# A change to a kernel

A Trainium2 kernel in raw Bass. Each change is traced through the code before it is run; then its result is given, and at the end why.

## The inputs

From the reference program:

~~~python
kernel_name = 'mk_macaron_d1_jaxref_r8_9a9d88'
~~~

The reference program's inputs, by name, type and shape:

~~~text
L0_attn_X: float32 [16, 256, 256]
L0_attn_Wq: float32 [256, 512]
L0_attn_Wk: float32 [256, 256]
L0_attn_Wv: float32 [256, 256]
L0_attn_Wo: float32 [512, 256]
L0_ffn_w_norm: float32 [256]
L0_ffn_w_router: float32 [256, 32]
L0_ffn_w_gate: float32 [32, 256, 176]
L0_ffn_w_up: float32 [32, 256, 176]
L0_ffn_w_down: float32 [32, 176, 256]
L0_ffn_sw_gate: float32 [256, 704]
L0_ffn_sw_up: float32 [256, 704]
L0_ffn_sw_down: float32 [704, 256]
L0_ffn_w_shared_gate: float32 [256, 1]
~~~

## The kernel

This version passes the check below. Parts that the changes do not touch are left out, as marked.

~~~python
from contextlib import ExitStack
import numpy as np
import concourse.bass as bass
from concourse import mybir
P = 128
F32 = mybir.dt.float32
F32R = mybir.dt.float32r
BF16 = mybir.dt.bfloat16
I32 = mybir.dt.int32
U32 = mybir.dt.uint32
ALU = mybir.AluOpType
ACT = mybir.ActivationFunctionType
AX = mybir.AxisListType
SEQS, SEQ, C = 16, 256, 256
T = SEQS * SEQ
KC = C // P
HEADS, KV_HEADS, HD = 16, 8, 32
REP = HEADS // KV_HEADS
E, TOPK, FE = 32, 4, 176
# ... lines 20 to 22 left out
BLK = 512
NB = T // BLK
TJ = BLK // P
MT = 6
LAST = FS - 5 * P
GU = 2 * MT - 1
RW = E + 2
# ... lines 30 to 38 left out
ZW = C + E
TILES = T // P
# ... lines 41 to 43 left out
def at_least(engine, sem, value):
    if isinstance(value, int) and value <= 0:
        return
    engine.wait_ge(sem, value)
# ... lines 48 to 50 left out
def split_matmul(nc, out, w_hi, w_lo, x_hi, x_lo, first, last):
    nc.tensor.matmul(out, w_hi, x_hi, start=first, stop=False)
    nc.tensor.matmul(out, w_lo, x_hi, start=False, stop=False)
    return nc.tensor.matmul(out, w_hi, x_lo, start=False, stop=last)
class SharedWeights:
    def __init__(self, nc, m, ins, sb, sem):
# ... lines 57 to 59 left out
        self.down = sb("raw_down", [P, MT, C], F32)
# ... lines 61 to 67 left out
        for c in range(GU):
# ... lines 69 to 72 left out
            else:
                for half, src in enumerate((g, u)):
                    at = slice(half * LAST, (half + 1) * LAST)
                    self.gu_splits.append((m.gu_hi[:, :, c, at], m.gu_lo[:, :, c, at], src[:, :, mt * P:FS]))
# ... lines 77 to 83 left out
    def load_rest(self, sp):
# ... lines 85 to 87 left out
        for at in (slice(0, LAST), slice(LAST, P)):
            sp.dma_start(self.down[at, MT - 1, :], self.ins["sw_down"][(MT - 1) * P:FS, :]).then_inc(self.down_loaded, 16)
    def high_gate_up(self, act):
        act.wait_ge(self.gu_loaded, 32)
        for hi, lo, raw in self.gu_splits:
            act.copy(hi, raw).then_inc(self.hi_made, 1)
# ... lines 94 to 96 left out
    def low_gate_up(self, dve):
        for n, (hi, lo, raw) in enumerate(self.gu_splits):
            dve.wait_ge(self.hi_made, n + 1)
            dve.tensor_tensor(lo, raw, hi.bitcast(F32), ALU.subtract).then_inc(self.lo_made, 1)
    def low_down(self, dve):
        dve.wait_ge(self.down_hi_made, 1)
        for hi, lo, raw in self.down_splits:
            dve.tensor_tensor(lo, raw, hi.bitcast(F32), ALU.subtract).then_inc(self.lo_made, 1)
        dve.tensor_copy(self.m.down_lo[LAST:P, MT - 1, :], self.m.zeros[LAST:P, 0:C]).then_inc(self.lo_made, 1)
class AttentionWeights:
# ... lines 107 to 139 left out
    def high_part(self, act, n):
# ... lines 141 to 143 left out
        act.copy(hi, raw).then_inc(self.hi_made, 1)
    def low_part(self, dve, n):
        hi, lo, raw = self.splits[n]
        dve.wait_ge(self.hi_made, n + 1)
        dve.tensor_tensor(lo, raw, hi.bitcast(F32), ALU.subtract)
class Front:
    def __init__(self, nc, m, src, sb, sem):
        self.m, self.src = m, src
        self.x = sb("x", [P, 2, TJ, C], F32)
# ... lines 153 to 170 left out
    def load(self, sp, b, q):
        sp.dma_start(self.x[:, q], self.src[bass.ds(b * BLK, BLK), :].rearrange("(j p) c -> p j c", p=P)
# ... lines 173 to 180 left out
    def statistics(self, dve, b, q, n):
        dve.wait_ge(self.x_loaded[q], 16 * (n + 1))
        for j in range(TJ):
            ins = dve.bn_stats(self.stats[:, j, :], self.x[:, q, j, :])
        self.step(dve, ins, apart=True)
        for j in range(TJ):
            ins = dve.bn_aggr(self.moments[:, q, j, :], self.stats[:, j, :])
        self.step(dve, ins)
        var, var_in = self.moments[:, q, :, 1], self.var_in
        self.step(dve, dve.tensor_scalar(var_in[:, q, 0, :], var, LN_EPS, None, ALU.add))
        self.step(dve, dve.reciprocal(var_in[:, q, 1, :], var_in[:, q, 0, :]))
        self.step(dve, dve.tensor_tensor(var_in[:, q, 1, :], var_in[:, q, 1, :], var, ALU.mult))
        dve.tensor_scalar(var_in[:, q, 1, :], var_in[:, q, 1, :], RMS_EPS, None, ALU.add).then_inc(self.vars_ready, 1)
# ... lines 194 to 204 left out
def setup(nc, m, ins, front, weights, scratch):
    ctx = ExitStack()
    with ctx:
        def sem(name):
            return ctx.enter_context(nc.semaphore(name))
# ... lines 210 to 219 left out
        with nc.Block() as block:
# ... lines 221 to 240 left out
            def _(pool):
# ... lines 242 to 252 left out
                for g in range(4):
                    at = slice(g * TILES, (g + 1) * TILES)
                    pool.memset(m.earlier[at, at], 1.0).then_inc(made, 1)
# ... lines 256 to 264 left out
            def _(act):
                act.wait_ge(loaded, (3 + KC) * 16)
                act.copy(m.router_hi[:], raw_router).then_inc(hi_made, 1)
            @block.vector
            def _(dve):
# ... lines 270 to 278 left out
                dve.tensor_tensor(m.router_lo[:], raw_router, m.router_hi[:].bitcast(F32), ALU.subtract)
                front.statistics(dve, 0, 0, 0)
def ffn(nc, m, tag, acc, front, ins, attention_next=False):
    ctx = ExitStack()
    with ctx:
        def sb(name, shape, dt, scope=ctx):
            return scope.enter_context(nc.sbuf_tensor(f"{name}_{tag}", shape, dt))
# ... lines 286 to 288 left out
        def sem(name):
            signals.append(nc.alloc_semaphore(name=f"{name}_{tag}"))
            return signals[-1]
        ROUTES = ((0, 1, 2), (2, 3, 4), (4, 5, 6), (6, 7, None))
        MERGED = 4
# ... lines 294 to 302 left out
        base = sb("base", [P, HELD_X, TJ, C], F32)
        x_hi = sb("x_hi", [P, HELD_X, KC, BLK], F32R)
        x_lo = sb("x_lo", [P, HELD_X, KC, BLK], F32R)
        logitsT = sb("logitsT", [P, BLK], F32)
# ... lines 307 to 320 left out
        silu = sb("silu", [P, 2, BLK], F32)
        act_gu = sb("act_gu", [P, 2, BLK], F32)
        a_hi = sb("a_hi", [P, MT, BLK], F32R)
        a_lo = sb("a_lo", [P, MT - 1, BLK], F32R)
# ... lines 325 to 332 left out
        with ExitStack() as until_routed:
            z = sb("z", [P, 2, TJ, C], F32, until_routed)
            x_hi_fourth = sb("x_hi_fourth", [P, KC, BLK], F32R, until_routed)
            x_lo_fourth = sb("x_lo_fourth", [P, KC, BLK], F32R, until_routed)
            base_fourth = sb("base_fourth", [P, TJ, C], F32, until_routed)
# ... lines 338 to 350 left out
        y = sb("y", [P, HELD_Y, C], F32)
        w_gu = sb("w_gu", [P, HELD_W, 2, KC, FE], F32)
        w_down = sb("w_down", [FD, HELD_W, 2, C], F32)
        spare = w_gu[:].rearrange("p n a k f -> p (n a k f)")[:, 0:2 * TJ * C].rearrange("p (q j c) -> p q j c", q=2, j=TJ)
# ... lines 355 to 358 left out
        zT = [psum(f"zT{k}", [P, BLK]) for k in range(KC)]
        small = psum("small", [P, BLK])
# ... lines 361 to 363 left out
        gu = [psum(f"gu{n}", [P, BLK]) for n in range(3)]
        down = [psum(f"down{n}", [P, 2, C]) for n in range(2)]
# ... lines 366 to 368 left out
        y_ps = gu[2][:, 0:C]
# ... lines 370 to 399 left out
        out_ready = sem("out_ready")
# ... lines 401 to 414 left out
        y_ready = sem("y_ready")
        y_scaled = sem("y_scaled")
        added = sem("added")
        def block_rows(dram, b):
            return dram[b * BLK:(b + 1) * BLK, :].rearrange("(j p) c -> p j c", p=P)
        def held(b):
            return {MERGED - 1: HELD_X, NB - 1: HELD_X - 1}.get(b, b % HELD_X)
        def down_bank(b, j):
            if b < NB - 1:
                return down[j // 2][:, j % 2, :]
            return (down[0][:, 0, :], down[1][:, 0, :], gu[2][:, 0:C], small[:, 0:C])[j]
# ... lines 426 to 442 left out
        def _(sp):
# ... lines 444 to 451 left out
            def store_z(r):
                sp.wait_ge(z_ready, TJ * (r + 1))
                sp.dma_start(block_rows(m.z_rows, r)[:, :, 0:C], z[:, r % 2]).then_inc(z_stored[r % 2], 16)
            def store_probs(r):
                sp.wait_ge(probs_ready, r + 1)
                sp.dma_start(block_rows(m.z_rows, r)[:, :, C:ZW], probs[:, r % 2]).then_inc(probs_stored[r % 2], 16)
# ... lines 458 to 460 left out
            def store_out(b):
                if b < MERGED:
                    sp.wait_ge(out_ready, TJ * (b + 1))
# ... lines 464 to 466 left out
            def store_last(half):
                b, n = NB - 1, TJ // 2
                sp.wait_ge(out_ready, TJ * b + (half + 1) * n)
# ... lines 470 to 520 left out
            for e in range(HELD_W, E):
                sp.wait_ge(gu_done, e - HELD_W + 1)
                load_gate_up(e)
                sp.wait_ge(y_ready, e - HELD_W + 1)
# ... lines 525 to 585 left out
        def _(pe):
            def turn(r):
                pe.wait_ge(z_ready, TJ * (r + 1))
                at_least(pe, lT_taken, r)
                for k in range(KC):
                    for j in range(TJ):
                        last = nc.tensor.transpose(zT[k][:, j * P:(j + 1) * P], z[:, r % 2, j, k * P:(k + 1) * P], m.ident[:])
                    last.then_inc(zT_ready, 1)
            def router(r):
                pe.wait_ge(lo_ready, KC * (r + 1))
                h = held(r)
                for k in range(KC):
                    last = split_matmul(nc, zT[0][:], m.router_hi[:, k, :], m.router_lo[:, k, :], x_hi[h][:, k, :],
                                        x_lo[h][:, k, :], k == 0, k == KC - 1)
                last.then_inc(lT_ready, 1)
            def turn_logits(r):
                pe.wait_ge(lT_taken, r + 1)
                at_least(pe, counted, r)
                for j in range(TJ):
                    last = nc.tensor.transpose(logits[:, j, :], logitsT[0:RW, j * P:(j + 1) * P], m.ident[0:RW, 0:RW])
                last.then_inc(logits_ready, 1)
            def count(r):
                pe.wait_ge(chosen_ready, r + 1)
                for j in range(TJ):
                    at = slice(j * E, (j + 1) * E)
                    for k in range(TOPK):
                        last = nc.tensor.matmul(upto[at, :], chosen[:, j * TOPK + k, :], m.upto[:], start=k == 0,
                                                stop=k == TOPK - 1)
                last.then_inc(pos_ready, 1)
# ... lines 615 to 618 left out
            def find(r):
                pe.wait_ge(in_tile_ready, 1)
                at_least(pe, lists_ready, r if r > 4 else r - 1)
                for n in range(4):
                    g, e = divmod(r * 4 + n, E8)
                    at = slice(g * TILES, (g + 1) * TILES)
                    last = nc.tensor.matmul(listed(r)[:, n, :], in_tile[at, e, :], rank[at, e, :], start=True, stop=True)
                last.then_inc(listed_ready, 1)
            def gate_up(b, c, k):
                if k == 0:
                    if weights and b == 0:
                        pe.wait_ge(weights.lo_made, c + 1 if c < GU - 1 else weights.gu_total)
                    behind = 3 if b < MERGED else 2
                    if c < behind:
                        at_least(pe, prod_ready, MT * b)
                    elif (c - behind) % 2 == 0:
                        pe.wait_ge(silu_ready, b * MT + (c - behind) // 2 + 1)
                    else:
                        pe.wait_ge(prod_ready, b * MT + (c - behind) // 2 + 1)
                last = split_matmul(nc, gu_bank(b, c)[:], m.gu_hi[:, k, c, :], m.gu_lo[:, k, c, :],
                                    x_hi[held(b)][:, k, :], x_lo[held(b)][:, k, :], k == 0, k == KC - 1)
                if k == KC - 1:
                    last.then_inc(gu_ready, 1)
            def down_proj(b, j, mts):
                bank = down_bank(b, j)
                if mts[0] == 0:
                    if b < NB - 1:
                        at_least(pe, out_ready, TJ * (b - 1) + 2 * (j // 2 + 1))
                    else:
                        pe.wait_ge(out_ready, TJ * b)
# ... lines 649 to 652 left out
                at = slice(j * P, (j + 1) * P)
                for mt in mts:
                    if j == 0:
                        pe.wait_ge(a_lo_ready, b * MT + mt + 1)
                    if mt < MT - 1:
                        last = split_matmul(nc, bank, a_hi[:, mt, at], a_lo[:, mt, at], m.down_hi[:, mt, :],
                                            m.down_lo[:, mt, :], mt == 0, False)
                    else:
                        nc.tensor.matmul(bank, a_hi[:, mt, at], m.down_hi[:, mt, :], start=False, stop=False)
                        last = nc.tensor.matmul(bank, a_hi[:, mt, at], m.down_lo[:, mt, :], start=False, stop=True)
                if mts[-1] == MT - 1 and j % 2 == 1:
                    last.then_inc(down_ready, 1)
# ... lines 665 to 712 left out
            def turn_rows(e):
# ... lines 714 to 717 left out
                for k in range(KC):
                    last = nc.tensor.transpose(xT_ps[:, k, :], gathered_rows[:, n, k:C:KC], m.ident[:])
                last.then_inc(xT_ready, 1)
            def gate_up_expert(e):
# ... lines 722 to 725 left out
                for k in range(KC):
                    last = nc.tensor.matmul(gu_ps, xT[:, e % 2, k, :],
                                            w_gu[:, n, :, k, :],
                                            start=k == 0, stop=k == KC - 1)
                last.then_inc(gu_done, 1)
            def turn_products(e):
                pe.wait_ge(prod_done, e + 1)
                pe.wait_ge(xT_copied, min(e + 2, E))
                for k in range(2):
                    last = nc.tensor.transpose(prodT_ps[:, k, :], prod[:, e % 2, k:FE:2], m.ident[:])
                last.then_inc(prodT_ready, 1)
            def down_expert(e):
# ... lines 738 to 743 left out
                for k in range(2):
                    last = nc.tensor.matmul(y_ps, prodT[:, e % 2, k, :], w_down[:, n, k, :], start=k == 0, stop=k == 1)
                last.then_inc(y_ready, 1)
# ... lines 747 to 767 left out
        def _(act):
# ... lines 769 to 783 left out
            def take_logits(r):
                act.wait_ge(lT_ready, r + 1)
                at_least(act, logits_ready, r)
                nc.scalar.copy(logitsT[0:RW, :], zT[0][0:RW, :]).then_inc(lT_taken, 1)
# ... lines 788 to 802 left out
            def a_hi_part(b, mt):
# ... lines 804 to 806 left out
                nc.scalar.copy(a_hi[rows_, mt, :], act_gu[rows_, mt % 2, :]).then_inc(a_hi_ready, 1)
# ... lines 808 to 846 left out
            def scale(e):
                act.wait_ge(y_ready, e + 1)
                at_least(act, added, 16 * (e - HELD_Y + 1))
                nc.scalar.activation(y[:, e % HELD_Y, :], y_ps, ACT.Copy,
                                     scale=gathered_rows[:, e % HELD_ROWS, C + e:C + e + 1]).then_inc(y_scaled, 1)
# ... lines 852 to 872 left out
        def _(dve):
            def step(ins_, apart=False):
                front.step(dve, ins_, apart)
            def x_lo_parts(r):
                for k in range(KC):
                    dve.wait_ge(hi_ready, r * KC + k + 1)
                    dve.scalar_tensor_tensor(out=x_lo[held(r)][:, k, :], in0=zT[k][:], scalar=m.w_norm[:, k:k + 1],
                                             in1=x_hi[held(r)][:, k, :].bitcast(F32), op0=ALU.mult,
                                             op1=ALU.subtract).then_inc(lo_ready, 1)
            def statistics(r):
                if r < NB:
                    front.statistics(dve, r, r % 2, r // 2)
            def top_experts(r):
# ... lines 886 to 889 left out
                step(dve.tensor_tensor(d[:], logits[:, :, 0:E], row_max[:].unsqueeze(2).to_broadcast([P, TJ, E]),
                                       ALU.subtract))
# ... lines 892 to 959 left out
            def a_lo_part(b, mt):
                dve.wait_ge(a_hi_ready, b * MT + mt + 1)
                if mt < MT - 1:
                    dve.tensor_tensor(a_lo[:, mt, :], act_gu[:, mt % 2, :], a_hi[:, mt, :].bitcast(F32),
                                      ALU.subtract).then_inc(a_lo_ready, 1)
                else:
                    dve.tensor_tensor(a_hi[LAST:P, mt, :], act_gu[0:LAST, mt % 2, :], a_hi[0:LAST, mt, :].bitcast(F32),
                                      ALU.subtract).then_inc(a_lo_ready, 1)
            def outputs(b, half):
# ... lines 969 to 976 left out
                for j in (2 * half, 2 * half + 1):
                    if b < MERGED or b == NB - 1:
                        under = base[h] if b < MERGED else back[b - MERGED]
                        dve.scalar_tensor_tensor(out=base[h][:, j, :], in0=down_bank(b, j), scalar=half_gate[:, b, j:j + 1],
                                                 in1=under[:, j, :], op0=ALU.mult, op1=ALU.add).then_inc(out_ready, 1)
                    else:
                        dve.tensor_scalar(base[h][:, j, :], down_bank(b, j), half_gate[:, b, j:j + 1], None,
                                          ALU.mult).then_inc(out_ready, 1)
# ... lines 985 to 987 left out
            def slot(b, f, r, s):
# ... lines 989 to 993 left out
                if b == 0:
                    statistics(s)
# ... lines 996 to 1010 left out
                if s is not None:
                    statistics(s + 1)
# ... lines 1013 to 1016 left out
                if s is not None:
                    statistics(s + 2)
# ... lines 1019 to 1054 left out
            def copy_rows(e):
                dve.wait_ge(xT_ready, e + 1)
                at_least(dve, gu_done, e - 1)
                for k in range(KC):
                    last = dve.tensor_scalar(xT[:, e % 2, k, :], xT_ps[:, k, :], m.w_norm_pairs[:, k:k + 1], None,
                                             ALU.mult)
                last.then_inc(xT_copied, 1)
# ... lines 1062 to 1065 left out
            def copy_products(e):
                dve.wait_ge(prodT_ready, e + 1)
                at_least(dve, y_ready, e - 1)
                dve.tensor_copy(prodT[:, e % 2], prodT_ps).then_inc(prodT_copied, 1)
            statistics(1)
# ... lines 1071 to 1082 left out
                product_expert(e)
                for p in middle:
                    followup(p)
                copy_products(e)
                followup(last_piece)
                if e < 4:
                    list_experts(4 + e)
            for p in range(behind_experts, LAST_PIECE + 2):
                followup(p)
                n = p - SPLITS_FROM
                if attention_weights and 0 <= n < len(attention_weights.splits):
                    attention_weights.low_part(dve, n)
                if 0 <= p - COMBINE_FROM < COMBINED - MERGED:
                    combine(MERGED + p - COMBINE_FROM)
    nc.clear_and_free_semaphores(signals)
    nc.all_engine_barrier()
def attention(nc, m, src, dst, front):
    ctx = ExitStack()
    with ctx:
        def sb(name, shape, dt):
            return ctx.enter_context(nc.sbuf_tensor(f"{name}_at", shape, dt))
        def psum(name, shape):
            return ctx.enter_context(nc.psum_tensor(f"{name}_at", shape, F32))
        def sem(name):
            return ctx.enter_context(nc.semaphore(f"{name}_at"))
        QT = SEQ // P
        GROUPS = 2
        UNITS = GROUPS * QT
        PIECES = 3
# ... lines 1112 to 1118 stand in the diff
        stats = sb("stats", [P, QT, 6], F32)
        moments = sb("moments", [P, QT, 2], F32)
        var_in = sb("var_in", [P, QT], F32)
        rstd = sb("rstd", [P, QT], F32)
        back = sb("back", [P, QT], F32)
        shift = sb("shift", [P, QT], F32)
        aT_hi = sb("aT_hi", [P, KC, SEQ], F32R)
        aT_lo = sb("aT_lo", [P, KC, SEQ], F32R)
        turned = sb("turned", [P, PIECES, 2, SEQ], F32)
        by_cos = sb("by_cos", [P, PIECES, 2, SEQ], F32)
        by_sin = sb("by_sin", [P, PIECES, 2, SEQ], F32)
        roped = sb("roped", [P, 2, 6, SEQ], F32)
        v = sb("v", [P, 2, QT, C], F32)
        capped = sb("capped", [P, 2, JH, W], F32)
        probs = sb("probs", [P, UNITS, JH, W], F32)
        both = sb("both", [P, GROUPS, JH, REP, P], F32)
        pv_sb = sb("pv_sb", [P, GROUPS, W], F32)
        BLOCKS = W // HD
        den_T = sb("den_T", [P, BLOCKS, HD], F32)
# ... lines 1138 to 1143 stand in the diff
        pj = [psum(f"pj{n}", [P, 2, SEQ]) for n in range(2)]
        xn_loaded = [sem(f"xn_loaded{n}") for n in range(HELD)]
        stored = [sem(f"stored{n}") for n in range(HELD)]
        stat = sem("stat")
        marks = sem("marks")
        pool_marks = sem("pool_marks")
        var_ready = sem("var_ready")
        rstd_ready = sem("rstd_ready")
        shift_ready = sem("shift_ready")
        a_ready = sem("a_ready")
        aT_ready = sem("aT_ready")
        aT_hi_ready = sem("aT_hi_ready")
        aT_lo_ready = sem("aT_lo_ready")
        piece_ready = sem("piece_ready")
        turned_ready = sem("turned_ready")
        sin_done = sem("sin_done")
        roped_ready = sem("roped_ready")
        v_copied = sem("v_copied")
        scores_ready = sem("scores_ready")
        capped_ready = sem("capped_ready")
        exp_ready = sem("exp_ready")
        probs_ready = sem("probs_ready")
        pv_done = sem("pv_done")
        summed = sem("summed")
        den_done = sem("den_done")
        taken = sem("taken")
        den_taken = sem("den_taken")
# ... lines 1171 to 1176 stand in the diff
            return dram[bass.ds(b * SEQ, SEQ), :].rearrange("(t p) c -> p t c", p=P)
        block = ctx.enter_context(nc.Block())
        @block.sync
        def _(sp):
            def load_norm(b):
                q = b % HELD
                at_least(sp, stored[q], 16 * (b // HELD))
                sp.dma_start(xn[:, q], seq_rows(src, b)).then_inc(xn_loaded[q], 16)
            def store(b):
                sp.wait_ge(x2_ready, b + 1)
                sp.dma_start(seq_rows(dst, b), xn[:, b % HELD]).then_inc(stored[b % HELD], 16)
            for b in range(HELD):
# ... lines 1189 to 1195 stand in the diff
                store(b)
# ... lines 1197 to 1203 stand in the diff
                pe.wait_ge(a_ready, b + 1)
                at_least(pe, x2_ready, b - 2)
                at_least(pe, turned_ready, b * PIECES)
                for k in range(KC):
                    for t in range(QT):
                        last = nc.tensor.transpose(pj[0][:, k, t * P:(t + 1) * P], a[:, t, k * P:(k + 1) * P], m.ident[:])
                last.then_inc(aT_ready, 1)
            def project(b, q, n, halves=(0, 1)):
                bank = pj[PIECE_BANK[n]]
                if n == 0:
                    at_least(pe, v_copied, b)
                    pe.wait_ge(aT_lo_ready, b + 1)
                elif n >= 2:
                    pe.wait_ge(turned_ready, b * PIECES + (2 if n == 2 else 1))
                for c in halves:
                    for k in range(KC):
                        if n < PIECES:
                            chunk = 2 * ((n - 1) % PIECES) + c
                            last = split_matmul(nc, bank[:, c, :], m.qk_hi[:, k, chunk, :], m.qk_lo[:, k, chunk, :],
                                                aT_hi[:, k, :], aT_lo[:, k, :], k == 0, k == KC - 1)
                        else:
                            at = slice(c * P, (c + 1) * P)
                            last = split_matmul(nc, bank[:, c, :], aT_hi[:, k, at], aT_lo[:, k, at],
                                                m.v_hi[:, k, :], m.v_lo[:, k, :], k == 0, k == KC - 1)
                if halves[-1] == 1:
                    last.then_inc(piece_ready, 1)
            def score_unit(b, q, u):
                g, t = u // QT, u % QT
                at_least(pe, capped_ready, b * UNITS + u)
# ... lines 1233 to 1235 left out
                n = REP * (SEQ - t * P)
                for j in range(JH):
                    r = slice(j * HD, (j + 1) * HD)
                    last = nc.tensor.matmul(
                        scores[:, j, 0:n].rearrange("p (r s) -> p r s", r=REP), roped[r, q, 4 + g, keys],
                        roped[r, q, REP * g:REP * g + REP, t * P:SEQ], start=True, stop=True)
                last.then_inc(scores_ready, 1)
            def weighted_values(b, q, u):
                g, t = u // QT, u % QT
                pe.wait_ge(probs_ready, b * UNITS + u + 1)
                if t == 0:
                    at_least(pe, taken, b * GROUPS + g)
                n = REP * (SEQ - t * P)
                for j in range(JH):
                    w = v[:, q, t, (JH * g + j) * HD:(JH * g + j + 1) * HD]
                    out = pv[j * HD:(j + 1) * HD, :].rearrange("p (r s) -> p r s", r=REP)[:, :, t * P:SEQ]
                    last = nc.tensor.matmul(out, w, probs[:, u, j, 0:n].rearrange("p (r s) -> p r s", r=REP),
                                            start=t == 0, stop=t == QT - 1)
                last.then_inc(pv_done, 1)
            def denominators(b, g):
                pe.wait_ge(summed, b * GROUPS + g + 1)
                at_least(pe, den_taken, b * GROUPS + g)
                for of_both in (False, True):
                    for j in range(JH):
                        if of_both:
                            weights = both[:, g, j]
                        else:
                            weights = probs[:, QT * g, j].rearrange("p (r s) -> p r s", r=REP)[:, :, 0:P]
                        at = slice(of_both * P, (of_both + 1) * P)
                        out = den[j * HD:(j + 1) * HD, :].rearrange("p (r s) -> p r s", r=REP)[:, :, at]
# ... lines 1266 to 1288 stand in the diff
                weighted_values(b, q, 0)
                score_unit(b, q, 2)
                if ahead:
                    project(b + 1, 1 - q, 2)
                    project(b + 1, 1 - q, 3, (1,))
                weighted_values(b, q, 1)
                score_unit(b, q, 3)
                if behind:
                    output(b - 1)
                denominators(b, 0)
                weighted_values(b, q, 2)
                if further:
                    transposes(b + 2)
            transposes(0)
            for n in range(4):
                project(0, 0, n)
            transposes(1)
            slot_of(0, 0, behind=False)
            with pe.Fori(0, SEQS // 2 - 2) as i:
                for q in range(2):
                    slot_of(i * 2 + (q + 1), 1 - q)
            slot_of(SEQS - 3, 1)
            slot_of(SEQS - 2, 0, further=False)
            slot_of(SEQS - 1, 1, ahead=False, further=False)
            weighted_values(SEQS - 1, 1, 3)
            denominators(SEQS - 1, 1)
            output(SEQS - 1)
        @block.scalar
        def _(act):
            def normalise(b, held):
                act.wait_ge(shift_ready, b + 1)
                at_least(act, aT_ready, b)
                for t in range(QT):
                    ins = nc.scalar.activation(a[:, t, :], xn[:, held, t, :], ACT.Identity, bias=shift[:, t:t + 1],
                                               scale=rstd[:, t:t + 1])
                ins.then_inc(a_ready, 1)
            def aT_hi_part(b):
                act.wait_ge(aT_ready, b + 1)
                at_least(act, piece_ready, 4 * b)
                nc.scalar.copy(aT_hi[:], pj[0][:]).then_inc(aT_hi_ready, 1)
            def copy_v(b, q):
                act.wait_ge(piece_ready, 4 * b + 4)
                at_least(act, pv_done, UNITS * (b - 1))
                nc.scalar.copy(v[:, q], pj[PIECE_BANK[3]][:]).then_inc(v_copied, 1)
            def cap(b, u):
                act.wait_ge(scores_ready, b * UNITS + u + 1)
                n = REP * (SEQ - u % QT * P)
                at_least(act, exp_ready, b * UNITS + max(u - 1, 0))
                nc.scalar.activation(capped[:, u % 2, :, 0:n], scores[:, :, 0:n], ACT.Tanh,
                                     scale=QK_SCALE / SOFTCAP).then_inc(capped_ready, 1)
            def exponential(b, u):
                act.wait_ge(capped_ready, b * UNITS + u + 1)
                at_least(act, den_done, (b - 1) * GROUPS + u // QT + 1)
                n = REP * (SEQ - u % QT * P)
                nc.scalar.activation(probs[:, u, :, 0:n], capped[:, u % 2, :, 0:n], ACT.Exp,
                                     scale=SOFTCAP).then_inc(exp_ready, 1)
            def take_values(b, g):
# ... lines 1346 to 1358 stand in the diff
                cap(b, 3)
                exponential(b, 3)
                if ahead:
                    copy_v(b + 1, 1 - q)
                if further:
                    normalise(b + 2, held)
                    aT_hi_part(b + 2)
            nc.scalar.activation(warm[:], m.w_norm[:, 0:1], ACT.Exp)
            normalise(0, 0)
            aT_hi_part(0)
# ... lines 1369 to 1374 stand in the diff
                    slot_of(i * HELD + n, n % 2, (n + 2) % HELD)
            slot_of(SEQS - 3, 1, (SEQS - 1) % HELD)
# ... lines 1377 to 1382 stand in the diff
                pool.wait_ge(var_ready, b + 1)
                at_least(pool, a_ready, b)
                pool.tensor_tensor(rstd[:], var_in[:], m.neg_half[:, 0, 0:QT], ALU.pow).then_inc(rstd_ready, 1)
                pool.tensor_scalar(back[:], moments[:, :, 0], -1.0, None, ALU.mult).then_inc(rstd_ready, 1)
                pool.wait_ge(rstd_ready, 2 * b + 2)
                pool.tensor_tensor(shift[:], back[:], rstd[:], ALU.mult).then_inc(shift_ready, 1)
            def rope(b, q, n):
                pool.wait_ge(turned_ready, b * PIECES + n + 1)
                at_least(pool, scores_ready, UNITS * (b - 1))
                c = 2 * ((n - 1) % PIECES)
                sin = m.sin[:].unsqueeze(1).to_broadcast([P, 2, SEQ])
                pool.tensor_tensor(by_sin[:, n], turned[:, n], sin, ALU.mult).then_inc(sin_done, 1)
                pool.wait_ge(sin_done, b * PIECES + n + 1)
                pool.tensor_tensor(roped[:, q, c:c + 2, :], by_cos[:, n], by_sin[:, n], ALU.add).then_inc(roped_ready, 1)
            def causal(b, u):
                wait_apart(pool, exp_ready, b * UNITS + u + 1, pool_marks)
                n = REP * (SEQ - u % QT * P)
                diag = probs[:, u, :, 0:n].rearrange("p j (r s) -> p j r s", r=REP)[:, :, :, 0:P]
# ... lines 1401 to 1418 stand in the diff
            for n in range(PIECES):
                rope(0, 0, n)
            slot_of(0, 0)
            with pool.Fori(0, SEQS // 2 - 2) as i:
                for q in range(2):
                    slot_of(i * 2 + (q + 1), 1 - q)
            slot_of(SEQS - 3, 1)
            slot_of(SEQS - 2, 0, further=False)
            slot_of(SEQS - 1, 1, ahead=False, further=False)
            front.scales(pool, 0, 0)
        @block.vector
        def _(dve):
            def statistics(b):
                q = b % HELD
                at_least(dve, shift_ready, b)
                dve.wait_ge(xn_loaded[q], 16 * (b // HELD + 1))
                for t in range(QT):
                    ins = dve.bn_stats(stats[:, t, :], xn[:, q, t, :])
                ins.then_inc(stat, 1)
                wait_apart(dve, stat, b * 2 + 1, marks)
                for t in range(QT):
                    ins = dve.bn_aggr(moments[:, t, :], stats[:, t, :])
                ins.then_inc(stat, 1)
                dve.wait_ge(stat, b * 2 + 2)
                dve.tensor_scalar(var_in[:], moments[:, :, 1], LN_EPS, None, ALU.add).then_inc(var_ready, 1)
            def aT_lo_part(b):
                dve.wait_ge(aT_hi_ready, b + 1)
                dve.tensor_tensor(aT_lo[:], pj[0][:], aT_hi[:].bitcast(F32), ALU.subtract).then_inc(aT_lo_ready, 1)
            def turn(b, n):
                dve.wait_ge(piece_ready, b * 4 + n + 1)
                at_least(dve, roped_ready, b * PIECES + (n + 1 - PIECES))
                cos = m.cos[:].unsqueeze(1).to_broadcast([P, 2, SEQ])
                bank = pj[PIECE_BANK[n]]
                dve.tensor_tensor(by_cos[:, n], bank[:], cos, ALU.mult)
                dve.stream_shuffle(turned[:, n], bank[:], [(i + HD // 2) % HD for i in range(HD)]).then_inc(turned_ready, 1)
            def add_tiles(b, g):
                dve.wait_ge(probs_ready, b * UNITS + QT * (g + 1))
                at_least(dve, den_done, (b - 1) * GROUPS + g + 1)
                first = probs[:, QT * g].rearrange("p j (r s) -> p j r s", r=REP)[:, :, :, P:SEQ]
                second = probs[:, QT * g + 1, :, 0:REP * P].rearrange("p j (r s) -> p j r s", r=REP)
                dve.tensor_tensor(both[:, g], first, second, ALU.add).then_inc(summed, 1)
            def invert(b, g):
                n = b * GROUPS + g
                dve.wait_ge(den_done, n + 1)
                dve.transpose(den_T[:].rearrange("p n d -> p (n d)"), den[:]).then_inc(den_taken, 1)
                dve.wait_ge(den_taken, n + 1)
                dve.reciprocal(inv_T[:], den_T[:, :, 0]).then_inc(inv_T_ready, 1)
                dve.wait_ge(inv_T_ready, n + 1)
                dve.transpose(inv_den[:], inv_T[:].unsqueeze(2).to_broadcast([P, BLOCKS, HD])).then_inc(inv_ready, 1)
# ... lines 1468 to 1509 stand in the diff
    m = Memory()
    ctx = ExitStack()
    with ctx:
        def sb(name, shape, dt):
            return ctx.enter_context(nc.sbuf_tensor(name, shape, dt))
        m.gu_hi = sb("gu_hi", [P, KC, GU, P], F32R)
        m.gu_lo = sb("gu_lo", [P, KC, GU, P], F32R)
        m.down_hi = sb("down_hi", [P, MT, C], F32R)
        m.down_lo = sb("down_lo", [P, MT, C], F32R)
        m.router_hi = sb("router_hi", [P, KC, P], F32R)
        m.router_lo = sb("router_lo", [P, KC, P], F32R)
        m.qk_hi = sb("qk_hi", [P, KC, 6, P], F32R)
        m.qk_lo = sb("qk_lo", [P, KC, 6, P], F32R)
        m.v_hi = sb("v_hi", [P, KC, C], F32R)
        m.v_lo = sb("v_lo", [P, KC, C], F32R)
        m.o = sb("o", [P, 4, C], F32)
        m.w_norm = sb("w_norm", [P, KC], F32)
        m.w_norm_pairs = sb("w_norm_pairs", [P, KC], F32)
        m.zeros = sb("zeros", [P, ZW], F32)
        m.cos = sb("cos", [P, SEQ], F32)
        m.sin = sb("sin", [P, SEQ], F32)
        m.ident = sb("ident", [P, P], F32)
        m.upto = sb("upto", [P, P], BF16)
        m.earlier = sb("earlier", [P, P], BF16)
        m.slot_f = sb("slot_f", [P, P], F32)
        m.part_f = sb("part_f", [P, 1], F32)
        m.pad_f = sb("pad_f", [P, 1], F32)
        m.tile_f = sb("tile_f", [P, 1], F32)
# ... lines 1538 to 1542 left out
        m.acc1 = nc.dram_tensor("acc1", [T + PAD, C], F32, kind="Internal").ap()
        m.x2 = nc.dram_tensor("x2", [T, C], F32, kind="Internal").ap()
# ... lines 1545 to 1559 left out
def rotary_tables():
    inv_freq = (np.float32(1.0) / np.float32(10000.0) ** (np.arange(0, HD, 2, dtype=np.float32) / np.float32(HD)))
    freqs = np.arange(SEQ, dtype=np.float32)[:, None] * inv_freq.astype(np.float32)[None, :]
# ... lines 1563 to 1565 left out
def kernel(**inputs):
# ... lines 1567 to 1570 left out
    arrays["X"] = arrays["X"].reshape(T, C)
# ... lines 1572 to 1574 left out
    out = nc.dram_tensor("out", [T + PAD, C], F32, kind="ExternalOutput").ap()
    build(nc, ins, out)
    result = run_bass_kernel_spmd(nc, [{f"in_{name}": a for name, a in arrays.items()}], core_ids=[0])
    return result.results[0]["out"][:T].reshape(SEQS, SEQ, C)
~~~

## The check

Each version is built for the chip and then run in the instruction-level simulator with its race detector on. The run must end, and the outputs must be finite and agree with the reference within bounds. A version can fail by a data race, a semaphore race, a deadlock, NaN or inf, wrong values, a read of memory that it has not written, or a refusal by the build. The simulator fills memory that was never written with NaN and refuses most reads of bytes that still belong to an earlier tile. The race detector takes semaphore waits and drains, with what follows from them, as order. Queue order serves between TensorE's matmuls and transposes, except in the row-tile case below; on another engine it does not order a compute instruction's write after an earlier compute instruction's read, whatever the distance. It also counts as data races, when nothing orders them, two engines on one PSUM bank and 32-partition quadrant, reads included; two matmuls from different row tiles of one tiling mode into one bank and quadrant; and two Pool instructions in which different Q7 cores both read or both write the same 16 partitions, the cores being counted from each operand's start partition. A wait on an engine's compute instruction covers its earlier compute instructions. Most reads of SBUF or PSUM bytes last written under another tensor's name are refused, padding included.

## Change 1, to the kernel above

~~~diff
--- before.py
+++ after.py
@@ -1112,7 +1112,7 @@
         JH = 4
         PIECE_BANK = (1, 0, 0, 1)
         W = REP * SEQ
-        HELD = 4
+        HELD = 6
         xn = sb("xn", [P, HELD, QT, C], F32)
         warm = sb("warm", [P, 1], F32)
         a = sb("a", [P, QT, C], F32)
@@ -1138,6 +1138,10 @@
         inv_T = sb("inv_T", [P, BLOCKS], F32)
         inv_den = sb("inv_den", [P, W], F32)
         y = sb("y", [P, GROUPS, W], F32)
+        y_hi = sb("y_hi", [P, GROUPS, W], F32R)
+        y_lo = sb("y_lo", [P, GROUPS, W], F32R)
+        o_hi = sb("o_hi", [P, 4, C], F32R)
+        o_lo = sb("o_lo", [P, 4, C], F32R)
         scores = psum("scores", [P, JH, W])
         pv = psum("pv", [P, W])
         den = psum("den", [P, W])
@@ -1171,6 +1175,10 @@
         inv_T_ready = sem("inv_T_ready")
         inv_ready = sem("inv_ready")
         y_ready = sem("y_ready")
+        y_hi_ready = sem("y_hi_ready")
+        y_lo_ready = sem("y_lo_ready")
+        o_hi_ready = sem("o_hi_ready")
+        o_lo_ready = sem("o_lo_ready")
         out_ready = sem("out_ready")
         x2_ready = sem("x2_ready")
         def seq_rows(dram, b):
@@ -1189,7 +1197,7 @@
                 load_norm(b)
             for b in range(SEQS):
                 if b == SEQS - 2:
-                    for n in range(HELD):
+                    for n in range(2 * BLK // SEQ):
                         sp.wait_ge(stored[n], 16)
                     for n in range(2):
                         front.load(sp, n, n)
@@ -1197,7 +1205,7 @@
                 if b + HELD < SEQS:
                     load_norm(b + HELD)
             for n in range(HELD):
-                sp.wait_ge(stored[n], 16 * (SEQS // HELD))
+                sp.wait_ge(stored[n], 16 * len(range(n, SEQS, HELD)))
         @block.tensor
         def _(pe):
             def transposes(b):
@@ -1266,23 +1274,26 @@
                         last = nc.tensor.matmul(out, m.ones_f[:], weights, start=True, stop=True)
                 last.then_inc(den_done, 1)
             def output(b):
-                pe.wait_ge(y_ready, b * GROUPS + GROUPS)
+                pe.wait_ge(o_lo_ready, 1)
+                pe.wait_ge(y_lo_ready, b * GROUPS + GROUPS)
                 pe.wait_ge(turned_ready, (b + 3) * PIECES if not isinstance(b, int) else min((b + 3) * PIECES, SEQS * PIECES))
                 for t in range(QT):
                     for g in range(GROUPS):
                         for r in range(REP):
                             at = slice(r * SEQ + t * P, r * SEQ + (t + 1) * P)
                             n = REP * g + r
-                            last = nc.tensor.matmul(pj[0][:, t, :], y[:, g, at], m.o[:, n, :], start=n == 0, stop=n == 3)
+                            last = split_matmul(nc, pj[0][:, t, :], y_hi[:, g, at], y_lo[:, g, at], o_hi[:, n, :],
+                                                o_lo[:, n, :], n == 0, n == 3)
                 last.then_inc(out_ready, 1)
             def slot_of(b, q, behind=True, ahead=True, further=True):
                 score_unit(b, q, 0)
                 if behind:
                     weighted_values(b - 1, 1 - q, 3)
-                    denominators(b - 1, 1)
                 if ahead:
                     project(b + 1, 1 - q, 0)
                     project(b + 1, 1 - q, 1)
+                if behind:
+                    denominators(b - 1, 1)
                 score_unit(b, q, 1)
                 if ahead:
                     project(b + 1, 1 - q, 3, (0,))
@@ -1346,13 +1357,20 @@
                 act.wait_ge(pv_done, b * UNITS + QT * (g + 1))
                 at_least(act, y_ready, b * GROUPS + (g - 1))
                 nc.scalar.copy(pv_sb[:, g, :], pv[:]).then_inc(taken, 1)
+            def y_hi_part(b, g):
+                act.wait_ge(y_ready, b * GROUPS + g + 1)
+                at_least(act, out_ready, b)
+                nc.scalar.copy(y_hi[:, g, :], y[:, g, :]).then_inc(y_hi_ready, 1)
             def slot_of(b, q, held, behind=True, ahead=True, further=True):
                 cap(b, 0)
                 exponential(b, 0)
                 if behind:
                     take_values(b - 1, 1)
+                    y_hi_part(b - 1, 0)
                 cap(b, 1)
                 exponential(b, 1)
+                if behind:
+                    y_hi_part(b - 1, 1)
                 cap(b, 2)
                 exponential(b, 2)
                 take_values(b, 0)
@@ -1369,6 +1387,7 @@
             normalise(1, 1)
             copy_v(0, 0)
             aT_hi_part(1)
+            nc.scalar.copy(o_hi[:], m.o[:]).then_inc(o_hi_ready, 1)
             slot_of(0, 0, 2, behind=False)
             with act.Fori(0, (SEQS - 4) // HELD) as i:
                 for n in range(1, HELD + 1):
@@ -1377,6 +1396,8 @@
             slot_of(SEQS - 2, 0, 0, further=False)
             slot_of(SEQS - 1, 1, 0, ahead=False, further=False)
             take_values(SEQS - 1, 1)
+            y_hi_part(SEQS - 1, 0)
+            y_hi_part(SEQS - 1, 1)
         @block.gpsimd
         def _(pool):
             def root(b):
@@ -1401,18 +1422,18 @@
                 pool.affine_select(out=diag, in_=diag, compare_op=ALU.is_ge, fill=zero, base=0,
                                    pattern=[[0, JH], [0, REP], [1, P]], channel_multiplier=-1).then_inc(probs_ready, 1)
             def slot_of(b, q, ahead=True, further=True):
+                if further:
+                    root(b + 2)
                 causal(b, 0)
                 if ahead:
                     rope(b + 1, 1 - q, 0)
                 causal(b, 1)
                 if ahead:
                     rope(b + 1, 1 - q, 1)
-                if further:
-                    root(b + 2)
                 causal(b, 2)
+                causal(b, 3)
                 if ahead:
                     rope(b + 1, 1 - q, 2)
-                causal(b, 3)
             zero = pool.to_reg(0.0)
             root(0)
             root(1)
@@ -1468,42 +1489,51 @@
             def divide(b, g):
                 dve.wait_ge(inv_ready, b * GROUPS + g + 1)
                 dve.wait_ge(taken, b * GROUPS + g + 1)
-                at_least(dve, out_ready, b)
                 dve.tensor_tensor(y[:, g, :], pv_sb[:, g, :], inv_den[:], ALU.mult).then_inc(y_ready, 1)
+            def y_lo_part(b, g):
+                dve.wait_ge(y_hi_ready, b * GROUPS + g + 1)
+                dve.tensor_tensor(y_lo[:, g, :], y[:, g, :], y_hi[:, g, :].bitcast(F32), ALU.subtract
+                                  ).then_inc(y_lo_ready, 1)
             def residual(b):
                 dve.wait_ge(out_ready, b + 1)
                 dve.tensor_tensor(xn[:, b % HELD], xn[:, b % HELD], pj[0][:], ALU.add).then_inc(x2_ready, 1)
             def slot_of(b):
                 behind, ahead, further = b > 0, b + 1 < SEQS, b + 2 < SEQS
-                if behind:
-                    invert(b - 1, 1)
+                if further:
+                    statistics(b + 2)
                 if ahead:
                     turn(b + 1, 0)
                     turn(b + 1, 1)
                 if behind:
+                    y_lo_part(b - 1, 0)
+                    invert(b - 1, 1)
                     divide(b - 1, 1)
-                if further:
-                    statistics(b + 2)
                 if ahead:
                     turn(b + 1, 2)
+                if behind:
+                    y_lo_part(b - 1, 1)
                 add_tiles(b, 0)
                 if behind:
                     residual(b - 1)
                 invert(b, 0)
-                add_tiles(b, 1)
                 if further:
                     aT_lo_part(b + 2)
                 divide(b, 0)
+                add_tiles(b, 1)
             statistics(0)
             statistics(1)
             aT_lo_part(0)
             for n in range(PIECES):
                 turn(0, n)
             aT_lo_part(1)
+            dve.wait_ge(o_hi_ready, 1)
+            dve.tensor_tensor(o_lo[:], m.o[:], o_hi[:].bitcast(F32), ALU.subtract).then_inc(o_lo_ready, 1)
             for b in range(SEQS):
                 slot_of(b)
+            y_lo_part(SEQS - 1, 0)
             invert(SEQS - 1, 1)
             divide(SEQS - 1, 1)
+            y_lo_part(SEQS - 1, 1)
             front.statistics(dve, 0, 0, 0)
             residual(SEQS - 1)
 def build(nc, ins, out):
~~~

### Trace

**1. The hunks in order.**
- `HELD` 4 to 6: `xn` slots, `xn_loaded`, `stored`, and the ACT loop trip count.
- New SBUF: `y_hi`, `y_lo`, `o_hi`, `o_lo`. Four new semaphores with matching names.
- SP: early wait over `2 * BLK // SEQ` slots; final counts from `len(range(n, SEQS, HELD))`.
- PE: `output` becomes a three-pass F32R product into `pj[0]`; `denominators(b - 1, 1)` moves behind two projections.
- ACT: `y_hi_part` twice a slot and after the loop; the `o_hi` copy.
- Pool: `root` moves to the front, and `causal(b, 3)` before the last `rope`.
- DVE: `divide` loses its `out_ready` wait; `y_lo_part` is new; statistics, `invert` and `add_tiles` are reordered; `o_lo` is made.

**2. Does the ACT loop still cover all sequences?** (16-4)//6 = 2 trips, n = 1..6, so b = 1..6 and 7..12; then 13, 14, 15 are explicit. Six is even, so n % 2 is the parity of b. The slot for b+2 is (n+2) % 6: at b=7, n=1 it is 3 = 9 % 6. `(SEQS - 1) % HELD` = 3 = 15 % 6. Covered.

**3. SP counts.** Loads 0..5 are free. Load 6 waits `stored[0]` >= 16, load 12 waits 32, and load 15 waits `stored[3]` >= 32 after store 9. Final counts: slots 0..3 take three stores (48), slots 4 and 5 take two (32), as `range` gives. Each slot's next store follows a wait for its last one, so no two DMAs share a semaphore in flight. At b=14 the front loads cover 1024 rows, which are sequences 0..3. The four waits name exactly those stores.

**4. SBUF space.** Attention, large tensors in bytes: xn 12288, a 2048, aT pair 4096, turned/by_cos/by_sin 18432, roped 12288, v 4096, capped 16384, probs 32768, both 8192, pv_sb 4096, den_T 2048, inv_den 2048, y 4096, y_hi and y_lo 8192, o_hi and o_lo 8192: 139264. Small ones add 164. Persistent: gu 22528, down 12288, router 2048, qk 12288, v 4096, o 4096, zeros 1152, cos and sin 2048, ident 512, the two BF16 tables 512, slot_f 512, small 28: 62108. `front.x` is 8192. The sum is 209728, against about 208 KiB, the usable size the Trainium skill's SBUF page gives after the descriptor scratch. About 3,100 bytes remain for the omitted lines of `Front` and `build`. The visible uses there (`neg_half`, `ones_f`, `stats`, `moments`, `var_in`) are small. No overflow is shown, though the total cannot be closed. PSUM stays at 4+1+1+2 = 8 banks.

**5. Operands.** `y_hi[:, g, at]` is 128 by 128 and `o_hi[:, n, :]` 128 by 256, all F32R, output 256 fp32 in half a bank. The group for t=1 starts after t=0 is complete, so clearing the bank's bits hurts no open group. `y_hi` and `o_hi` are written whole by ACT, the lows by DVE, before PE reads: `o_lo_ready` follows `o_hi_ready`, and `y_lo_ready` follows `y_hi_ready`.

**6. Is `y` overwritten while still read?** `divide(b, 0)` writes `y[:, 0]`, last read by ACT `y_hi_part(b-1, 0)` and by DVE `y_lo_part(b-1, 0)`. Queue order on DVE does not serve. In slot b, however, `residual(b - 1)` precedes it and waits `out_ready` >= b; `output(b-1)` waited `y_lo_ready` >= 2b, which covers both reads. For `divide(b, 1)` in slot b+1, the same residual in slot b covers `y_lo_part(b-1, 1)`. The removed wait guarded PE reads of `y`, and PE no longer reads it.

**7. `y_hi` and `y_lo` reuse.** `y_hi_part(b, g)` waits `out_ready` >= b, so `output(b-1)` has finished with both buffers, and `y_lo_part(b-1)` is before that output. `y_lo_part(b, g)` waits `y_hi_ready`, inheriting the order. At b=0 no wait is needed; inside the loop the first value is 0, harmless.

**8. `inv_den`, `den` and `both`.** `divide(b, 0)` reads `inv_den`; `invert(b, 1)` rewrites it after waiting on its own `den_taken` increment, a later DVE instruction, so the read is covered. The following divide/invert pair closes likewise. PE rewrites `den` after `den_taken`. `summed` still counts (b,0), (b,1). `denominators(b-1, 1)` still follows `weighted_values(b-1, 3)`, so the `den_done` wait of `exponential(b, 3)` still covers that read of `probs`.

**9. Deadlock, a middle slot b=5.**
- DVE: statistics(7) needs root(6), from Pool slot 4. turn(6,0) and turn(6,1) need PE's two projections, which now precede `denominators(4,1)`.
- y_lo(4,0) needs ACT y_hi(4,0), after take_values(4,1), after `weighted_values(4,3)`, after causal(4,3). divide(4,0) ended earlier in DVE slot 4.
- invert(4,1) needs `denominators(4,1)`, whose `summed` 10 comes from add_tiles(4,1), last in DVE slot 4. divide(4,1) needs take_values(4,1).
- ACT y_hi(4,1) follows exp(5,1), which needs score(5,1), after `denominators(4,1)`, and then divide(4,1), which needs neither.
- turn(6,2) needs project(6,2), after score(5,2), which waits cap(5,1); that is ahead of y_hi(4,1).
- score(5,3) needs cap(5,2), behind y_hi(4,1), already free. `output(4)` needs `y_lo_ready` 10 and `turned_ready` 21; both are earlier in DVE than residual(4).
- invert(5,0) follows `denominators(5,0)`. aT_lo(7) needs aT_hi(7), behind PE transposes(7), which wait `x2_ready` 5 from residual(4) and take_values(5,0) through `weighted_values(5,2)`. ACT take_values(5,0) waits `y_ready` 9, divide(4,0).

No edge returns.

**10. Pool order.** root(7) first waits statistics(7) and `a_ready` 7, normalise(6) at the end of ACT slot 4, which does not need Pool slot 5. rope(6,2) behind causal(5,3): exp(5,3) needs project(6,2), guarded by turn(6,1), never by rope(6,2). The next user of rope(6,2) is slot 6. `by_sin` reuse is covered by later `sin_done` waits on newer Pool instructions.

**11. Banks.** `output` enters `pj[0]` after turn(b+1,2); residual reads after `out_ready`; transposes wait `x2_ready`. Piece 3 enters `pj[1]` after turn(b+1,0), and piece 0 after `v_copied`.

**12. Start and end.** ACT makes `o_hi` after aT_hi(1), DVE `o_lo` after aT_lo(1); both precede slot 0, and PE first needs them in slot 1. At the end ACT does take(15,1), y_hi(15,0), y_hi(15,1); DVE y_lo(15,0), invert, divide, y_lo(15,1). y_hi(15,0) needs `out_ready` 15, given by PE in slot 15. The counts reach 32 for `output(15)`.

**13. Weighing.** No fault is found. The three-term product fits the precision pattern used elsewhere. The riskiest access is the overwrite of `y` in `divide`, closed by `dve.wait_ge(out_ready, b + 1)` in `residual` together with `pe.wait_ge(y_lo_ready, ...)`. The remaining doubt is the roughly 3 KiB of SBUF left for unseen tensors. The forecast is a pass.

Verdict before the run: it passes the check (chance of passing: 87 in 100).

### Result

The version passed the check. It also gave the right result on a Trainium2 chip.

## Why change 1 passed

A near version deadlocked:

~~~text
DeadlockException: Deadlock detected!
simulate(): machine quiescent with 42 timeline(s) still parked — deadlock:
  core 0 I-4979: parked on SemWait { wait: SyncWait { sync_type: semaphore, id: 161, ant_name: Some("x2_ready_at"), wait_mode: sem_ge_imm, wait_value: Some(1), wait_reg: None }, receive_overhead_ns: 0 }
  core 0 I-5265: parked on SemWait { wait: SyncWait { sync_type: semaphore, id: 138, ant_name: Some("aT_lo_ready_at"), wait_mode: sem_ge_reg, wait_value: None, wait_reg: Some("PE_tmp_5262") }, receive_overhead_ns: 29 }
~~~

From that version to this one (the hunks that bear on the fault; 7 others are left out):

~~~diff
--- before.py
+++ after.py
@@ -1366,4 +1367,5 @@
                 if behind:
                     take_values(b - 1, 1)
+                    y_hi_part(b - 1, 0)
                 cap(b, 1)
                 exponential(b, 1)
@@ -1379,6 +1381,4 @@
                 if further:
                     normalise(b + 2, held)
-                y_hi_part(b, 0)
-                if further:
                     aT_hi_part(b + 2)
             nc.scalar.activation(warm[:], m.w_norm[:, 0:1], ACT.Exp)
@@ -1397,4 +1397,5 @@
             slot_of(SEQS - 1, 1, 0, ahead=False, further=False)
             take_values(SEQS - 1, 1)
+            y_hi_part(SEQS - 1, 0)
             y_hi_part(SEQS - 1, 1)
         @block.gpsimd
@@ -1517,8 +1517,8 @@
                     residual(b - 1)
                 invert(b, 0)
-                add_tiles(b, 1)
                 if further:
                     aT_lo_part(b + 2)
                 divide(b, 0)
+                add_tiles(b, 1)
             statistics(0)
             statistics(1)
~~~

The easiest break is a DVE–ACT cycle. DVE's `slot_of` issues `aT_lo_part(b + 2)` ahead of `divide(b, 0)`, and it waits on `aT_hi_ready`. ACT must therefore reach `aT_hi_part(b + 2)` without needing `divide(b, 0)`. Here it does: `aT_hi_part(b + 2)` directly follows `normalise(b + 2, held)`, and `y_hi_part(b - 1, 0)` stands a slot later, after `take_values(b - 1, 1)`.

The near version had `y_hi_part(b, 0)` between those two. In slot 0 its `act.wait_ge(y_ready, b * GROUPS + g + 1)` asks for 1, which `divide(0, 0)` gives. DVE stands before that at `aT_lo_part(2)`, waiting for `aT_hi_ready` 3, whose copy is queued behind the blocked ACT instruction.

The message fits. I-4979, waiting for `x2_ready` 1, is likely SP's `store(0)`, since `residual(0)` is never reached. I-5265, with a register wait on `aT_lo_ready`, is likely PE's `project(2, 0, 0)` in the first `Fori` trip, asking for 3. The two parked instructions shown are victims; the ACT–DVE pair comes from the code. The deciding rule also comes from the code: a blocking wait holds everything behind it on its engine. The near version with only the ACT move made is not run.

The trace in hindsight. The forecast was right. Step 9 decided it, by walking the middle slot across DVE, ACT, PE and Pool. It lists aT_lo(7), aT_hi(7) and divide(4,0), but closes the last with "ended earlier in DVE slot 4" without writing that aT_lo(6) stands before it and needs aT_hi(6) from ACT slot 4. That link holds because y_hi(4,0) is in ACT slot 5; it is the one that broke nearby. Step 13 ranked the overwrite of `y` as riskiest instead, and its closing lines do hold. The total of 209728 bytes and the about 3,100 left recount correctly. Step 4 rested partly on left-out lines; the successful build settles that doubt.

To carry over. When a split adds a copy on one engine that waits for another engine's result, list what the producer's queue must finish before that result, and check that none of it comes from an instruction behind the new copy.
